# A change to a kernel

A Trainium2 kernel in Tile for eight cores. Each change is traced through the code before it is run; then its result is given, and at the end why.

## The inputs

From the reference program:

~~~python
kernel_name = 'mk_hybrid_d1_jaxref_r8_0e3858'
~~~

The reference program's inputs, by name, type and shape, before any split over the cores:

~~~text
L0_attn_a_hidden_states: bfloat16 [4, 1024, 128]
L0_attn_a_Wq: bfloat16 [128, 128]
L0_attn_a_bq: bfloat16 [128]
L0_attn_a_Wk: bfloat16 [128, 128]
L0_attn_a_bk: bfloat16 [128]
L0_attn_a_Wv: bfloat16 [128, 128]
L0_attn_a_bv: bfloat16 [128]
L0_attn_a_Wo: bfloat16 [128, 128]
L0_attn_a_bo: bfloat16 [128]
L0_attn_b_Wq: bfloat16 [128, 128]
L0_attn_b_bq: bfloat16 [128]
L0_attn_b_Wk: bfloat16 [128, 128]
L0_attn_b_bk: bfloat16 [128]
L0_attn_b_Wv: bfloat16 [128, 128]
L0_attn_b_bv: bfloat16 [128]
L0_attn_b_Wo: bfloat16 [128, 128]
L0_attn_b_bo: bfloat16 [128]
L0_ffn_gate_w: bfloat16 [32, 128]
L0_ffn_gate_bias: bfloat16 [32]
L0_ffn_expert_gate: bfloat16 [32, 64, 128]
L0_ffn_expert_up: bfloat16 [32, 64, 128]
L0_ffn_expert_down: bfloat16 [32, 128, 64]
L0_ffn_shared_gate: bfloat16 [128, 128]
L0_ffn_shared_up: bfloat16 [128, 128]
L0_ffn_shared_down: bfloat16 [128, 128]
~~~

## The kernel

This version passes the check below.

~~~python
from contextlib import ExitStack
import numpy as np
import ml_dtypes
import concourse.bass as bass
import concourse.tile as tile
from concourse import mybir
from concourse.libnrt import (
    PhysicalAddress,
    get_dma_mask_from_physical,
    logical_to_physical_core_id,
)
from concourse.kernels.custom_comms.operand import DstId, remote_transfer
F32 = mybir.dt.float32
F32R = mybir.dt.float32r
BF16 = mybir.dt.bfloat16
F16 = mybir.dt.float16
I32 = mybir.dt.int32
ACT = mybir.ActivationFunctionType
ALU = mybir.AluOpType
AX = mybir.AxisListType
NC = 8
S, E = 1024, 128
OWN = 512
LH, RH = 25, 9
NK = LH + OWN + RH
QB = 86
NB = 6
SCALE = 8.0 ** -0.5
NEG = -1e30
def input_shard_spec():
    return {"L0_attn_a_hidden_states": (("core_a", "core_b"), None, None)}
def _block(b):
    nq = min(QB, OWN - QB * b)
    return nq, nq + LH + RH
def _mask_table():
    m = np.zeros((2, QB, NB, 128), np.float32)
    for hf in range(2):
        for b in range(NB):
            nq, nk = _block(b)
            i = hf * OWN + QB * b + np.arange(nq)[:, None]
            j = hf * OWN + QB * b - LH + np.arange(nk)[None, :]
            cs = i // 10 * 10
            ce = np.minimum(cs + 10, S)
            ok = ((j >= cs) & (j < ce)) | ((j >= i - 25) & (j < cs))
            ok &= (j >= 0) & (j < S)
            m[hf, :nq, b, :nk] = np.where(ok, 0.0, NEG)
    return m.reshape(2, QB, NB * 128).astype(ml_dtypes.bfloat16)
def _const_f32():
    c = np.zeros((128, 132), np.float32)
    c[:, :128] = np.eye(128)
    for j in range(4):
        c[:, 128 + j] = (np.arange(128) // 8) % 4 == j
    return c
def _selector():
    m = np.zeros((32, 16, 128), np.float16)
    for pr in range(16):
        m[2 * pr, pr, 0:64] = 1
        m[2 * pr + 1, pr, 64:128] = 1
    return m.reshape(32, 16 * 128)
def kernel(tc, ins, outs):
    nc = tc.nc
    out = outs[0]
    g = lambda k: ins["L0_" + k]
    V, A, P, T = nc.vector, nc.scalar, nc.gpsimd, nc.tensor
    pid = nc.partition_id()
    hf = pid % 2
    x_in = g("attn_a_hidden_states")
    mask_d = nc.inline_tensor(_mask_table(), name="mask_tab")
    sel_d = nc.inline_tensor(_selector(), name="selector")
    cf_d = nc.inline_tensor(_const_f32(), name="const_f32")
    with (
        nc.allow_low_precision(reason="fp16/bf16 operands with fp32 accumulation"),
        nc.allow_non_contiguous_dma(reason="small bias loads"),
        tc.tile_pool(name="const", bufs=1) as cp,
        tc.tile_pool(name="work", bufs=2) as wp,
        tc.tile_pool(name="big", bufs=1) as bp,
        tc.tile_pool(name="rot3", bufs=3) as rp,
        tc.tile_pool(name="epool", bufs=5) as ep,
        tc.tile_pool(name="dram", bufs=2, space=bass.MemoryType.DRAM) as dp,
        tc.tile_pool(name="ps_s", bufs=3, space=bass.MemoryType.PSUM) as pss,
        tc.tile_pool(name="ps_m", bufs=1, space=bass.MemoryType.PSUM) as psm,
        tc.tile_pool(name="ps_a", bufs=1, space=bass.MemoryType.PSUM) as psa,
        ExitStack() as ctx,
    ):
        xs = bp.tile([128, OWN], F16, name="xs")
        xr = bp.tile([128, OWN], F16, name="xr")
        gas = [bp.tile([128, 8, 2, E], BF16, name=f"ga{hx}") for hx in range(2)]
        ctx.enter_context(tc.manual_schedule())
        xo = cp.tile([128, 4, E], BF16, name="xo")
        nc.sync.dma_start(
            out=xo[:].rearrange("p (h t) e -> p h (t e)", h=2),
            in_=x_in[0, bass.ds(hf * OWN, OWN), :].rearrange("(h p t) e -> p h (t e)", h=2, t=2))
        xh = cp.tile([LH + RH, E], BF16, name="xh")
        cf = cp.tile([128, 132], F32, name="cf")
        nc.scalar.dma_start(out=cf[:], in_=cf_d[:, :])
        nc.scalar.dma_start(out=xh[:], in_=x_in[0, OWN - LH:OWN + RH, :])
        ident = cf[:, 0:128]
        hms = cf[:, 128:132]
        nhalf = cp.tile([128, 8], F32, name="nhalf")
        V.memset(nhalf[:], -0.5)
        idb = cp.tile([128, 128], BF16, name="idb")
        wT, wn = {}, {}
        small = ("attn_a_Wk", "attn_a_Wv", "attn_a_Wq", "attn_a_Wo",
                 "ffn_gate_w", "ffn_shared_gate", "ffn_shared_up", "ffn_shared_down",
                 "attn_b_Wq", "attn_b_Wk", "attn_b_Wv", "attn_b_Wo")
        def load_w(eng, k):
            w = cp.tile([g(k).shape[0], 128], BF16, name=k + "_n")
            eng.dma_start(out=w[:], in_=g(k)[:, :])
            wn[k] = w
        load_w(nc.gpsimd, small[0])
        load_w(nc.scalar, small[1])
        load_w(nc.gpsimd, small[2])
        mk = cp.tile([QB, NB, 128], BF16, name="mk")
        nc.scalar.dma_start(
            out=mk[:],
            in_=mask_d[bass.ds(hf, 1), :, :].rearrange("o q (b k) -> (o q) b k", b=NB))
        bcol_b = cp.tile([128, 4], BF16, name="bcol_b")
        bcols = ("attn_a_bq", "attn_a_bv", "attn_b_bq", "attn_b_bk")
        nc.sync.dma_start(out=bcol_b[:, 0:1], in_=g(bcols[0])[:].unsqueeze(1))
        brow = cp.tile([128, 3, 128], BF16, name="brow")
        brows = ("attn_a_bo", "attn_b_bo", "attn_b_bv")
        dperm = dp.tile([16, 128, 2, 64], BF16, name="dperm")
        for s in range(2):
            nc.sync.dma_start(
                out=dperm[:, :, s], in_=g("ffn_expert_down").rearrange("(e s) h i -> s e h i", s=2)[s])
        egT = cp.tile([128, 16, 128], BF16, name="egT")
        nc.sync.dma_start_transpose(
            egT[:].rearrange("p e i -> p (e i)"), g("ffn_expert_gate").rearrange("e i h -> (e i) h"))
        euT = cp.tile([128, 16, 128], BF16, name="euT")
        nc.sync.dma_start_transpose(
            euT[:].rearrange("p e i -> p (e i)"), g("ffn_expert_up").rearrange("e i h -> (e i) h"))
        edT = cp.tile([128, 16, 128], BF16, name="edT")
        nc.sync.dma_start_transpose(
            edT[:].rearrange("p e h -> p (e h)"), dperm[:].rearrange("e h s i -> (e h) (s i)"))
        gb_b = cp.tile([128, 32], BF16, name="gb_b")
        sel = cp.tile([32, 16, 128], F16, name="sel_w")
        def late_loads():
            load_w(nc.gpsimd, small[3])
            nc.gpsimd.dma_start(out=bcol_b[:, 1:2], in_=g(bcols[1])[:].unsqueeze(1))
            nc.gpsimd.dma_start(out=brow[:, 0], in_=g(brows[0])[:].unsqueeze(0).to_broadcast([128, 128]))
            for k in small[4:]:
                load_w(nc.gpsimd, k)
            for i, k in list(enumerate(brows))[1:]:
                nc.gpsimd.dma_start(out=brow[:, i], in_=g(k)[:].unsqueeze(0).to_broadcast([128, 128]))
            nc.gpsimd.dma_start(out=gb_b[:], in_=g("ffn_gate_bias")[:].unsqueeze(0).to_broadcast([128, 32]))
            nc.gpsimd.dma_start(out=sel[:].rearrange("e p k -> e (p k)"), in_=sel_d[:, :])
            for i in range(2, 4):
                nc.gpsimd.dma_start(out=bcol_b[:, i:i + 1], in_=g(bcols[i])[:].unsqueeze(1))
        def transpose_w(keys, dts):
            ps = psm.tile([128, 512], F32, name="m")
            pb = ps[:].bitcast(BF16)
            for i, k in enumerate(keys):
                n = g(k).shape[0]
                T.transpose(pb[:, 128 * i:128 * i + n], wn[k][:], idb[:n, :n])
            for i, (k, dt) in enumerate(zip(keys, dts)):
                n = g(k).shape[0]
                w = cp.tile([128, n], dt, name=k)
                V.tensor_copy(w[:], pb[:, 128 * i:128 * i + n])
                wT[k] = w
        def ln_stats(src, n, t):
            st = wp.tile([128, 4, 6], F32, name="ln_st")
            mv = wp.tile([128, 4, 2], F32, name="ln_mv", bufs=4)
            for i in range(t):
                V.bn_stats(st[:n, i], src[:n, i])
            for i in range(t):
                V.bn_aggr(mv[:n, i], st[:n, i])
            rr = wp.tile([128, 4], F32, name="ln_rr", bufs=4)
            P.tensor_scalar(rr[:n, :t], mv[:n, :t, 1], 1e-5, 1.0, ALU.add, ALU.mult)
            P.tensor_tensor(rr[:n, :t], rr[:n, :t], nhalf[:n, :t], ALU.pow)
            return mv, rr
        def ln_apply(dst, src, n, t, mvrr):
            mv, rr = mvrr
            for i in range(t):
                V.tensor_scalar(dst[:n, i], src[:n, i], mv[:n, i, 0:1], rr[:n, i:i + 1],
                                ALU.subtract, ALU.mult)
        def small_ps():
            return psm.tile([128, 512], F32, name="m")
        def slot_ps():
            return pss.tile([128, 2, 512], F32, name="s")[:, 0]
        def moe_pre(xin, hx, bank=small_ps):
            src = xin[:, 2 * hx:2 * hx + 2]
            st = ln_stats(src, 128, 2)
            yield
            xl = wp.tile([128, 2, E], F32, name="xl_m")
            ln_apply(xl, src, 128, 2, st)
            ps = bank()
            for t in range(2):
                T.transpose(ps[:, 128 * t:128 * t + 128], xl[:, t], ident)
            xT32 = wp.tile([128, 256], F32, name="xT32")
            V.tensor_copy(xT32[:], ps[:, 0:256])
            xT16 = wp.tile([128, 256], F16, name="xT16")
            A.copy(xT16[:], ps[:, 0:256])
            yield xT16
            pl = bank()
            for t in range(2):
                T.matmul(pl[:, 32 * t:32 * t + 32], lhsT=xT32[:, 128 * t:128 * t + 128], rhs=gw[:],
                         start=True, stop=True, skip_group_check=True)
            th = wp.tile([128, 2, 32], F32, name="th")
            A.activation(th[:].rearrange("p t e -> p (t e)"), pl[:, 0:64], ACT.Tanh, scale=0.5)
            yield
            ch = wp.tile([128, 2, 32], F32, name="ch")
            V.scalar_tensor_tensor(out=ch[:], in0=th[:], scalar=0.5,
                                   in1=gbh[:].unsqueeze(1).to_broadcast([128, 2, 32]), op0=ALU.mult, op1=ALU.add)
            sco = wp.tile([128, 2, 32], F32, name="sco")
            P.tensor_scalar(sco[:], th[:], 0.5, 0.5, ALU.mult, ALU.add)
            mx = wp.tile([128, 2, 4, 8], F32, name="mx")
            for t in range(2):
                for gr in range(4):
                    V.max(mx[:, t, gr], ch[:, t, 8 * gr:8 * gr + 8])
            gs = wp.tile([128, 2, 8], F32, name="gs")
            V.memset(gs[:], -3e38)
            yield
            V.tensor_tensor(gs[:, :, 0:4].unsqueeze(3), mx[:, :, :, 0:1], mx[:, :, :, 1:2], ALU.add)
            gm = wp.tile([128, 2, 8], F32, name="gm")
            for t in range(2):
                V.max(gm[:, t], gs[:, t])
            gsel = wp.tile([128, 2, 4], F32, name="gsel")
            V.tensor_tensor(gsel[:], gs[:, :, 0:4], gm[:, :, 1:2].to_broadcast([128, 2, 4]), ALU.is_ge)
            mkd = wp.tile([128, 2, 32], F32, name="mkd")
            V.tensor_tensor(mkd[:].rearrange("p t (g e) -> p (t g) e", g=4),
                            ch[:].rearrange("p t (g e) -> p (t g) e", g=4),
                            gsel[:].rearrange("p t g -> p (t g)").unsqueeze(2).to_broadcast([128, 8, 8]),
                            ALU.mult)
            m8 = wp.tile([128, 2, 8], F32, name="m8")
            rep = wp.tile([128, 2, 32], F32, name="rep")
            for t in range(2):
                V.max(m8[:, t], mkd[:, t])
            for t in range(2):
                V.match_replace(rep[:, t], m8[:, t], mkd[:, t], -1e30)
            wk = wp.tile([128, 2, 32], F32, name="wk")
            sm = wp.tile([128, 2], F32, name="sm")
            for t in range(2):
                V.scalar_tensor_tensor(out=wk[:, t], in0=rep[:, t], scalar=-1e29, in1=sco[:, t],
                                       op0=ALU.is_lt, op1=ALU.mult, accum_out=sm[:, t:t + 1])
            V.tensor_scalar(sm[:], sm[:], 1e-20, 0.4, ALU.add, ALU.mult)
            V.reciprocal(sm[:], sm[:])
            for t in range(2):
                V.tensor_scalar(wk[:, t], wk[:, t], sm[:, t:t + 1], None, ALU.mult)
            yield
            pw = bank()
            for t in range(2):
                T.transpose(pw[0:32, 128 * t:128 * t + 128], wk[:, t], ident)
            wTs = wp.tile([32, 256], F16, name="wTs")
            V.tensor_copy(wTs[:], pw[0:32, 0:256])
            yield src, xT16, wTs
        def last(gen):
            for r in gen:
                pass
            return r
        def moe_hidden():
            return (wp.tile([128, 17, 256], F16, name="H"), wp.tile([128, 16, 256], F16, name="wB"))
        def w_dma(wTs, wB):
            wd = dp.tile([32, 256], F16, name="wd")
            nc.sync.dma_start(out=wd[:], in_=wTs[:])
            for s in range(2):
                nc.sync.dma_start(
                    out=wB[64 * s:64 * s + 64],
                    in_=wd[:].rearrange("(e s) t -> s e t", s=2)[s].unsqueeze(0).to_broadcast([64, 16, 256]))
        def w_pe(wTs, wB, k):
            sc = pss.tile([128, 2, 512], F32, name="s")
            for i in range(4):
                T.matmul(sc[:, i // 2, 256 * (i % 2):256 * (i % 2) + 256], lhsT=sel[:, 4 * k + i], rhs=wTs[:],
                         start=True, stop=True, skip_group_check=True)
            A.copy(wB[:, 4 * k:4 * k + 4].rearrange("p a b -> p (a b)"), sc[:].rearrange("p a b -> p (a b)"))
        def slot_mm(xT16, pp, evac):
            sc = pss.tile([128, 2, 512], F32, name="s")
            n = 2 if pp < 8 else 1
            for kk, (we, ws) in enumerate(((egT, sgT), (euT, suT))):
                for i in range(n):
                    lhsT = we[:, 2 * pp + i] if pp < 8 else ws[:]
                    T.matmul(sc[:, kk, 256 * i:256 * i + 256], lhsT=lhsT, rhs=xT16[:],
                             start=True, stop=True, skip_group_check=True)
            a = wp.tile([128, 512], F16, name="silu", bufs=6)
            A.activation(a[:, 0:256 * n], sc[:, 0, 0:256 * n], ACT.Silu)
            up = sc[:, 1, 0:256 * n]
            if evac:
                ub = wp.tile([128, 512], F16, name="up", bufs=6)
                A.copy(ub[:, 0:256 * n], up)
                up = ub[:, 0:256 * n]
            return a[:, 0:256 * n], up
        def slot_hu(H, pp, au):
            hp = H[:, 2 * pp:2 * pp + au[0].shape[1] // 256].rearrange("p a b -> p (a b)")
            V.tensor_tensor(hp, *au, ALU.mult)
        def moe_mul(eng, H, wB, pp):
            hp = H[:, 2 * pp:2 * pp + 2].rearrange("p a b -> p (a b)")
            eng.tensor_tensor(hp, hp, wB[:, 2 * pp:2 * pp + 2].rearrange("p a b -> p (a b)"), ALU.mult)
        def moe_down(H, acc, prs):
            for pr in prs:
                for t in range(2):
                    T.matmul(acc[:, 128 * t:128 * t + 128], lhsT=H[:, pr, 128 * t:128 * t + 128],
                             rhs=(edT[:, pr] if pr < 16 else sdT[:]),
                             start=(pr == 16 and t == 0), stop=(pr == 15), skip_group_check=True)
        def moe_out(dst, acc, src):
            V.tensor_tensor(dst[:].rearrange("p t e -> p (t e)"), acc[:, 0:256],
                            src.rearrange("p t e -> p (t e)"), ALU.add)
        def step(gen, n=1):
            for _ in range(n):
                r = next(gen, None)
            return r
        xlh = bp.tile([128, 1, E], F32, name="xl_h")
        xl = bp.tile([128, 4, E], F32, name="xl_a")
        st = ln_stats(xo, 128, 4)
        sth = ln_stats(xh[:].unsqueeze(1), LH + RH, 1)
        late_loads()
        V.tensor_copy(idb[:], ident)
        bcol = cp.tile([128, 4], F32, name="bcol")
        bqs = cp.tile([128, 1], F32, name="bqs")
        gbh = cp.tile([128, 32], F32, name="gbh")
        V.tensor_copy(bcol[:, 0:1], bcol_b[:, 0:1])
        transpose_w(small[0:3], [F32] * 3)
        ln_apply(xl, xo, 128, 4, st)
        ln_apply(xlh, xh[:].unsqueeze(1), LH + RH, 1, sth)
        xT = bp.tile([128, NK], F32, name="xT_a")
        pt = pss.tile([128, 2, 512], F32, name="s")
        for t in range(4):
            T.transpose(pt[:, 0, 128 * t:128 * t + 128], xl[:, t], ident)
        T.transpose(pt[:, 1, 0:LH + RH], xlh[:LH + RH, 0], ident[:LH + RH, :LH + RH])
        V.tensor_copy(xT[:, LH:LH + OWN].rearrange("f (h p t) -> f h t p", h=2, t=2),
                      pt[:, 0].rearrange("f (h t p) -> f h t p", h=2, t=2))
        A.copy(xT[:, 0:LH], pt[:, 1, 0:LH])
        A.copy(xT[:, LH + OWN:], pt[:, 1, LH:LH + RH])
        kT = bp.tile([128, NK], F32, name="kT_a")
        pk = pss.tile([128, 2, 512], F32, name="s")
        T.matmul(pk[:, 0], lhsT=wT["attn_a_Wk"][:], rhs=xT[:, 0:512], start=True, stop=True)
        T.matmul(pk[:, 1, 0:NK - 512], lhsT=wT["attn_a_Wk"][:], rhs=xT[:, 512:], start=True, stop=True)
        A.copy(kT[:, 0:512], pk[:, 0])
        A.copy(kT[:, 512:], pk[:, 1, 0:NK - 512])
        qm = bp.tile([128, 4, OWN], F32, name="qm_a")
        pq = pss.tile([128, 2, 512], F32, name="s")
        T.matmul(pq[:, 0], lhsT=wT["attn_a_Wq"][:], rhs=xT[:, LH:LH + OWN], start=True, stop=True)
        q32 = bp.tile([128, OWN], F32, name="q32_a")
        V.tensor_scalar(q32[:], pq[:, 0], bcol[:, 0:1], SCALE, ALU.add, ALU.mult)
        for j in range(4):
            V.tensor_scalar(qm[:, j], q32[:], hms[:, j:j + 1], None, ALU.mult)
        vb = bp.tile([128, NB, 16, 10], F32R, name="vb_a")
        on = cp.tile([128, NB, 16, 2], F32, name="ones_a")
        vp = bp.tile([128, 8, 4, 160], F16, name="vp")
        P.memset(vp[:].rearrange("p a b c -> p (a b c)"), 0.0)
        V.memset(on[:].rearrange("p b h d -> p (b h d)"), 1.0)
        V.tensor_copy(vb[:, :, :, 8:10], on[:])
        pv = pss.tile([128, 2, 512], F32, name="s")
        for b in range(NB):
            nq, nk = _block(b)
            T.matmul(pv[:nk, b // 4, 128 * (b % 4):128 * (b % 4) + 128], lhsT=xT[:, QB * b:QB * b + nk],
                     rhs=wT["attn_a_Wv"][:], start=True, stop=True, skip_group_check=True)
        for b0, b1, i in ((0, 4, 0), (4, 5, 1), (5, 6, 1)):
            nk = _block(b0)[1]
            c0 = 128 * (b0 % 4)
            V.tensor_copy(vb[:nk, b0:b1, :, 0:8].rearrange("p b h d -> p (b h) d"),
                          pv[:nk, i, c0:c0 + 128 * (b1 - b0)].rearrange("p (h d) -> p h d", d=8))
        oT = bp.tile([128, OWN], F32, name="oT_a")
        pes, os_ = {}, {}
        def a_qk(b):
            nq, nk = _block(b)
            q0 = QB * b
            pes[b] = wp.tile([128, 4, 4 * QB], F32R, name="pe")
            sc = [pss.tile([128, 2, 512], F32, name="s") for _ in range(2)]
            for j in range(4):
                for gg in range(4):
                    T.matmul(sc[gg // 2][:nk, gg % 2, j * nq:(j + 1) * nq],
                             lhsT=kT[32 * gg:32 * gg + 32, q0:q0 + nk],
                             rhs=qm[32 * gg:32 * gg + 32, j, q0:q0 + nq],
                             start=(j == 0), stop=False, skip_group_check=True)
            for gg in range(4):
                T.matmul(sc[gg // 2][:nk, gg % 2, 0:4 * nq], lhsT=mk[:nq, b, 0:nk],
                         rhs=idb[:nq, 0:nq].unsqueeze(1).to_broadcast([nq, 4, nq]),
                         start=False, stop=True, skip_group_check=True)
            for gp in range(2):
                A.activation(pes[b][:nk, 2 * gp:2 * gp + 2, 0:4 * nq], sc[gp][:nk, :, 0:4 * nq], ACT.Exp)
        def a_pv(b):
            nq, nk = _block(b)
            acc = psa.tile([128, 512], F32, name="a")
            for h in range(16):
                hw = min(16, h + 8)
                T.matmul(acc[:nq, h * 10:hw * 10],
                         lhsT=pes[b][:nk, h // 4, (h % 4) * nq:(h % 4 + 1) * nq],
                         rhs=vb[:nk, b, h:hw, :].rearrange("p h d -> p (h d)"),
                         start=True, stop=True, skip_group_check=True)
            av = acc[:nq, 0:160].rearrange("p (h d) -> p h d", d=10)
            rc = wp.tile([128, 16, 1], F32, name="rc")
            V.reciprocal(rc[:nq], av[:, :, 8:9])
            os_[b] = wp.tile([128, 16, 8], F32, name="o_a")
            V.tensor_tensor(os_[b][:nq], av[:, :, 0:8], rc[:nq].to_broadcast([nq, 16, 8]), ALU.mult)
        def a_tr(b):
            nq, nk = _block(b)
            pt = psm.tile([128, 512], F32, name="m")
            T.transpose(pt[:, 0:nq], os_[b][:nq].rearrange("p h d -> p (h d)"), ident[:nq, :nq])
            V.tensor_scalar(oT[:, QB * b:QB * b + nq], pt[:, 0:nq], bcol[:, 1:2], None, ALU.add)
        x1 = bp.tile([128, 4, E], F32, name="x1")
        def a_wo(hx):
            ps = psm.tile([128, 512], F32, name="m")
            for t in range(2):
                lhsT = oT[:].rearrange("f (h p t) -> f h t p", h=2, t=2)[:, hx, t]
                T.matmul(ps[:, 128 * t:128 * t + 128], lhsT=lhsT, rhs=wT["attn_a_Wo"][:],
                         start=True, stop=True, skip_group_check=True)
            V.tensor_tensor(x1[:, 2 * hx:2 * hx + 2].rearrange("p t e -> p (t e)"), ps[:, 0:256],
                            xb[:, 2 * hx:2 * hx + 2].rearrange("p t e -> p (t e)"), ALU.add)
        a_qk(0)
        transpose_w(small[3:4], [F32])
        a_qk(1)
        a_pv(0)
        xb = bp.tile([128, 4, E], F32, name="xb")
        P.tensor_tensor(xb[:], xo[:], brow[:, 0:1].to_broadcast([128, 4, 128]), ALU.add)
        for b in range(2, NB):
            a_qk(b)
            if b == 2:
                V.tensor_copy(bcol[:, 1:4], bcol_b[:, 1:4])
                V.tensor_scalar(bqs[:], bcol[:, 2:3], SCALE, None, ALU.mult)
                V.tensor_scalar(gbh[:], gb_b[:], 0.5, None, ALU.add)
            a_tr(b - 2)
            a_pv(b - 1)
            if b == 3:
                transpose_w(small[4:], [F32] + [BF16] * 6 + [F32])
                sgT, suT, sdT, gw = (wT["ffn_" + k] for k in ("shared_gate", "shared_up", "shared_down", "gate_w"))
            if b == 4:
                a_wo(0)
                p0 = moe_pre(x1, 0)
                step(p0)
        a_tr(NB - 2)
        xT0 = step(p0)
        a_pv(NB - 1)
        step(p0, 2)
        a_tr(NB - 1)
        a_wo(1)
        cc = ctx.enter_context(tc.collective(
            replica_groups=[list(range(NC))], sems=3, shared_outs=[xr[:], gas[0][:], gas[1][:]]))
        x2 = bp.tile([128, 4, E], F32, name="x2")
        x2b = bp.tile([128, 4, E], F32, name="x2b")
        qb = bp.tile([128, 4, OWN], F16, name="qm_b")
        kb = bp.tile([128, 2, OWN], F16, name="kT_b")
        def b_v(si, t0, n, ps):
            V.tensor_tensor(
                vp[:, 4 * si + t0:4 * si + t0 + n].rearrange("p t g (j c) -> p t (g j) c", c=40)[:, :, :, 0:8],
                ps.rearrange("p (t h d) -> p t h d", t=n, d=8),
                brow[:, 2].rearrange("p (h d) -> p h d", d=8).unsqueeze(1).to_broadcast([128, n, 16, 8]), ALU.add)
        def b_own(hx):
            c = slice(256 * hx, 256 * hx + 256)
            P.tensor_tensor(x2b[:, 2 * hx:2 * hx + 2], x2[:, 2 * hx:2 * hx + 2],
                            brow[:, 1:2].to_broadcast([128, 2, 128]), ALU.add)
            st = ln_stats(x2[:, 2 * hx:2 * hx + 2], 128, 2)
            yield
            xl = wp.tile([128, 2, E], F32, name="xl_m")
            ln_apply(xl, x2[:, 2 * hx:2 * hx + 2], 128, 2, st)
            ps = psm.tile([128, 512], F32, name="m")
            for t in range(2):
                T.transpose(ps[:, 128 * t:128 * t + 128], xl[:, t], ident)
            V.tensor_copy(xs[:, c], ps[:, 0:256])
            yield
            ps = pss.tile([128, 2, 512], F32, name="s")
            T.matmul(ps[:, 0, 0:256], lhsT=wT["attn_b_Wq"][:], rhs=xs[:, c], start=True, stop=True, skip_group_check=True)
            T.matmul(ps[:, 1, 0:256], lhsT=wT["attn_b_Wk"][:], rhs=xs[:, c], start=True, stop=True, skip_group_check=True)
            for t in range(2):
                T.matmul(ps[:, 0, 256 + 128 * t:384 + 128 * t], lhsT=xs[:, c][:, 128 * t:128 * t + 128],
                         rhs=wT["attn_b_Wv"][:], start=True, stop=True, skip_group_check=True)
            q16 = wp.tile([128, 256], F16, name="q16")
            A.activation(q16[:], ps[:, 0, 0:256], ACT.Identity, bias=bqs[:], scale=SCALE)
            A.activation(kb[:, 0, c], ps[:, 1, 0:256], ACT.Identity, bias=bcol[:, 3:4])
            for j in range(4):
                V.tensor_scalar(qb[:, j, c], q16[:], hms[:, j:j + 1], None, ALU.mult)
            b_v(0, 2 * hx, 2, ps[:, 0, 256:512])
            yield
        def moe_first(p0, p1, xT0):
            h0, h1 = moe_hidden(), moe_hidden()
            m0, m1 = {}, {}
            def a0(*pps):
                for pp in pps:
                    m0[pp] = slot_mm(xT0, pp, pp in (0, 1, 2, 3, 4, 5))
            def b0(*pps):
                for pp in pps:
                    slot_hu(h0[0], pp, m0[pp])
            step(p1)
            a0(8, 0)
            step(p0)
            a0(1)
            xT1 = step(p1)
            b0(8, 0)
            a0(2)
            step(p1)
            w_dma(step(p0)[2], h0[1])
            b0(1)
            a0(3, 4)
            step(p1)
            a0(5)
            step(p1)
            b0(2, 3)
            wTs1 = step(p1)[2]
            a0(6)
            b0(4, 5)
            a0(7)
            b0(6)
            m1[8] = slot_mm(xT1, 8, False)
            b0(7)
            for i in range(8):
                m1[i] = slot_mm(xT1, i, False)
                slot_hu(h1[0], (8, *range(8))[i], m1[(8, *range(8))[i]])
                moe_mul(P if i % 2 == 0 else V, *h0, i)
                if i in (1, 2, 3, 4):
                    w_pe(wTs1, h1[1], i - 1)
                if i >= 4:
                    moe_mul(P if i in (5, 6) else V, *h1, i - 4)
            slot_hu(h1[0], 7, m1[7])
            for i in range(4, 8):
                moe_mul(P if i == 4 else V, *h1, i)
            return h0, h1
        def moe_end(h, src, dst):
            acc = psa.tile([128, 512], F32, name="a")
            moe_down(h[0], acc, (16, *range(16)))
            moe_out(dst, acc, src)
        h0, h1 = moe_first(p0, moe_pre(x1, 1), xT0)
        moe_end(h0, x1[:, 0:2], x2[:, 0:2])
        o0, o1 = b_own(0), b_own(1)
        step(o0)
        moe_end(h1, x1[:, 2:4], x2[:, 2:4])
        step(o1)
        step(o0, 2)
        def send():
            for arm in tc.SwitchCoreId([mybir.EngineType.Pool], n=256):
                dst = logical_to_physical_core_id(arm.logical ^ 1, arm.node_id_4, trn_type="TRN2")
                pa = PhysicalAddress.from_phys(dst)
                mask = get_dma_mask_from_physical(arm.pa.phys, dst)
                cc.remote_dma_fused([remote_transfer(
                    dst_ids=[DstId(rid=pa.rid, pnc=pa.pnc)], dma_engine_mask=mask,
                    remote_sem=cc.sems[0].sem, src=xs[:], dst=xr[:])])
                cc.wait_inc(cc.sems[0], bin(mask).count("1"), acquire=[xr[:]])
        def kv_partner():
            ps = pss.tile([128, 2, 512], F32, name="s")
            T.matmul(ps[:, 0], lhsT=wT["attn_b_Wk"][:], rhs=xr[:], start=True, stop=True)
            for t in range(4):
                T.matmul(ps[:, 1, 128 * t:128 * t + 128], lhsT=xr[:, 128 * t:128 * t + 128],
                         rhs=wT["attn_b_Wv"][:], start=True, stop=True, skip_group_check=True)
            A.activation(kb[:, 1], ps[:, 0], ACT.Identity, bias=bcol[:, 3:4])
            b_v(1, 0, 4, ps[:, 1])
        units = [(qh, kt) for qh in range(2) for kt in range(8)]
        NU = len(units)
        es, ss, dns, pns, oaccs = {}, {}, {}, {}, {}
        x3 = bp.tile([128, 4, E], F32, name="x3")
        def qk(m):
            qh, kt = units[m // 2]
            p, si, t = m % 2, kt // 4, kt % 4
            if p == 0:
                es[m // 2] = ep.tile([128, 2, 2, 2, 2, 256], BF16, name="e")
            sc = [pss.tile([128, 2, 512], F32, name="s") for _ in range(2)]
            for jx in range(2):
                for gg in range(4):
                    T.matmul(sc[gg // 2][:, gg % 2, 256 * jx:256 * jx + 256],
                             lhsT=kb[32 * gg:32 * gg + 32, si, 128 * t:128 * t + 128],
                             rhs=qb[32 * gg:32 * gg + 32, 2 * p + jx, 256 * qh:256 * qh + 256],
                             start=True, stop=True, skip_group_check=True)
            for gp in range(2):
                A.activation(es[m // 2][:, p, gp].rearrange("p i j q -> p i (j q)"), sc[gp][:], ACT.Exp)
        def den(m):
            n, p = m // 2, m % 2
            if p == 0:
                dns[n] = psm.tile([128, 512], F32, name="m")
            for i in range(8):
                gp, gi, jx = i // 4, i // 2 % 2, i % 2
                T.matmul(dns[n][:, 0:256], lhsT=idb[:], rhs=es[n][:, p, gp, gi, jx],
                         start=(p == 0 and i == 0), stop=(p == 1 and i == 7))
            if p == 1:
                rcp = rp.tile([128, 256], BF16, name="rcp")
                dsb = rp.tile([128, 256], F32, name="dsb")
                V.tensor_copy(dsb[:], dns[n][:, 0:256])
                V.reciprocal(rcp[:], dsb[:])
                pns[n] = es[n][:].bitcast(F16)
                for u in range(4):
                    dst = pns[n][:, u // 2, u % 2].rearrange("p i j q -> p (i j) q")
                    src = es[n][:, u // 2, u % 2].rearrange("p i j q -> p (i j) q")
                    for eng, lo, hi in {2: ((V, 0, 2), (P, 2, 4)), 3: ((P, 0, 4),)}.get(u, ((V, 0, 4),)):
                        eng.tensor_tensor(dst[:, lo:hi], src[:, lo:hi],
                                          rcp[:].unsqueeze(1).to_broadcast([128, hi - lo, 256]), ALU.mult)
        def pv(n):
            qh, kt = units[n]
            if kt == 0:
                oaccs[qh] = psa.tile([128, 512], F32, name="a")
            for j in range(4):
                for gg in range(4):
                    T.matmul(oaccs[qh][32 * gg:32 * gg + 32, 0:256],
                             lhsT=vp[:, kt, gg, 32 * j:32 * j + 32], rhs=pns[n][:, j // 2, gg // 2, gg % 2, j % 2],
                             start=(kt == 0 and j == 0), stop=(kt == 7 and j == 3), skip_group_check=True)
            if kt == 7:
                obs[qh] = wp.tile([128, 256], F32, name="ob")
                V.tensor_copy(obs[qh][:], oaccs[qh][:, 0:256])
        obs = {}
        def wo(qh):
            ps = slot_ps()
            for t in range(2):
                T.matmul(ps[:, 128 * t:128 * t + 128], lhsT=obs[qh][:, 128 * t:128 * t + 128],
                         rhs=wT["attn_b_Wo"][:], start=True, stop=True, skip_group_check=True)
            V.tensor_tensor(x3[:, 2 * qh:2 * qh + 2].rearrange("p t e -> p (t e)"), ps[:, 0:256],
                            x2b[:, 2 * qh:2 * qh + 2].rearrange("p t e -> p (t e)"), ALU.add)
        qk(0)
        step(o1)
        for m in range(2 * NU):
            if m == 0:
                step(o1)
                send()
            if m == 7:
                kv_partner()
            if m + 1 < 2 * NU:
                qk(m + 1)
            if m % 2 == 0 and m >= 6:
                pv(m // 2 - 3)
            den(m)
            if m == 21:
                wo(0)
                p0 = moe_pre(x3, 0, slot_ps)
            if m == 25:
                step(p0)
        xT0 = step(p0)
        pv(NU - 3)
        pv(NU - 2)
        step(p0)
        pv(NU - 1)
        step(p0)
        wo(1)
        ov = out.rearrange("b (c h p t) e -> p (b c) h (t e)", c=2, h=2, t=2)
        ys = [bp.tile([128, 2, E], BF16, name=f"y{hx}") for hx in range(2)]
        def gather(hx):
            return cc.remote_dma_broadcast_einops(gas[hx][:], ys[hx][:], remote_sem=cc.sems[1 + hx],
                                                  repeat="R p t e -> S p R t e")
        def store(hx, inc):
            cc.wait_inc(cc.sems[1 + hx], inc, acquire=[gas[hx][:]])
            nc.sync.dma_start(out=ov[:, :, hx], in_=gas[hx][:].rearrange("p r t e -> p r (t e)"))
        h0, h1 = moe_first(p0, moe_pre(x3, 1, slot_ps), xT0)
        moe_end(h0, x3[:, 0:2], ys[0])
        i0 = gather(0)
        moe_end(h1, x3[:, 2:4], ys[1])
        i1 = gather(1)
        store(0, i0)
        store(1, i1)
~~~

## The check

Each version is built for the chip and then run in the instruction-level simulator with its race detector on. The run must end, and the outputs must be finite and agree with the reference within bounds. A version can fail by a data race, a semaphore race, a deadlock, NaN or inf, wrong values, a read of memory that it has not written, or a refusal by the build. The simulator fills memory that was never written with NaN and refuses most reads of bytes that still belong to an earlier tile. Tile gives a tile its slot at its first write; tiles of one tag take their slots in the order in which the code first writes them, while other ready work may be reordered; a deadlock over slots is found when the kernel is built.

## Change 1, to the kernel above

~~~diff
--- before.py
+++ after.py
@@ -27,6 +27,7 @@
 NB = 6
 SCALE = 8.0 ** -0.5
 NEG = -1e30
+SAFE = 60.0
 def input_shard_spec():
     return {"L0_attn_a_hidden_states": (("core_a", "core_b"), None, None)}
 def _block(b):
@@ -46,10 +47,11 @@
             m[hf, :nq, b, :nk] = np.where(ok, 0.0, NEG)
     return m.reshape(2, QB, NB * 128).astype(ml_dtypes.bfloat16)
 def _const_f32():
-    c = np.zeros((128, 132), np.float32)
+    c = np.zeros((128, 148), np.float32)
     c[:, :128] = np.eye(128)
     for j in range(4):
         c[:, 128 + j] = (np.arange(128) // 8) % 4 == j
+    c[:, 132:] = np.arange(128)[:, None] // 8 == np.arange(16)
     return c
 def _selector():
     m = np.zeros((32, 16, 128), np.float16)
@@ -91,7 +93,7 @@
             out=xo[:].rearrange("p (h t) e -> p h (t e)", h=2),
             in_=x_in[0, bass.ds(hf * OWN, OWN), :].rearrange("(h p t) e -> p h (t e)", h=2, t=2))
         xh = cp.tile([LH + RH, E], BF16, name="xh")
-        cf = cp.tile([128, 132], F32, name="cf")
+        cf = cp.tile([128, 148], F32, name="cf")
         nc.scalar.dma_start(out=cf[:], in_=cf_d[:, :])
         nc.scalar.dma_start(out=xh[:], in_=x_in[0, OWN - LH:OWN + RH, :])
         ident = cf[:, 0:128]
@@ -99,6 +101,9 @@
         nhalf = cp.tile([128, 8], F32, name="nhalf")
         V.memset(nhalf[:], -0.5)
         idb = cp.tile([128, 128], BF16, name="idb")
+        hblk = cp.tile([128, 16], BF16, name="hblk")
+        ones = cp.tile([128, 1], F32, name="ones")
+        V.memset(ones[:], 1.0)
         wT, wn = {}, {}
         small = ("attn_a_Wk", "attn_a_Wv", "attn_a_Wq", "attn_a_Wo",
                  "ffn_gate_w", "ffn_shared_gate", "ffn_shared_up", "ffn_shared_down",
@@ -173,6 +178,31 @@
             for i in range(t):
                 V.tensor_scalar(dst[:n, i], src[:n, i], mv[:n, i, 0:1], rr[:n, i:i + 1],
                                 ALU.subtract, ALU.mult)
+        def safe_heads(sq_q, sq_k, bank):
+            nq, n = len(sq_q), len(sq_q) + len(sq_k)
+            ps = bank()
+            for i, sq in enumerate((*sq_q, *sq_k)):
+                T.matmul(ps[:, 16 * i:16 * i + 16], lhsT=sq, rhs=hblk[:], start=True, stop=True, skip_group_check=True)
+            mx = wp.tile([128, 2, 16], F32, name="sh_mx")
+            for i, (lo, hi) in enumerate(((0, nq), (nq, n))):
+                V.tensor_reduce(mx[:, i], ps[:, 16 * lo:16 * hi].rearrange("p (t h) -> p h t", h=16),
+                                axis=AX.X, op=ALU.max)
+            yield
+            ps = bank()
+            for i in range(2):
+                T.transpose(ps[0:16, 128 * i:128 * i + 128], mx[:, i], ident)
+            m2 = wp.tile([16, 2], F32, name="sh_m2")
+            V.tensor_reduce(m2[:], ps[0:16, 0:256].rearrange("h (a t) -> h a t", a=2), axis=AX.X, op=ALU.max)
+            ok = wp.tile([16, 1], F32, name="sh_ok")
+            V.tensor_scalar(ok[:], m2[:, 0:1], m2[:, 1:2], SAFE * SAFE, ALU.mult, ALU.is_le)
+            yield
+            ps = bank()
+            T.matmul(ps[0:1, 0:1], lhsT=ok[:], rhs=ones[0:16], start=True, stop=True)
+            cnt = wp.tile([1, 1], I32, name="sh_cnt")
+            V.tensor_copy(cnt[:], ps[0:1, 0:1])
+            yield cnt
+        def unsafe(cnt):
+            return nc.values_load(cnt[0:1, 0:1], min_val=0, max_val=16) < 16
         def small_ps():
             return psm.tile([128, 512], F32, name="m")
         def slot_ps():
@@ -186,8 +216,8 @@
             ps = bank()
             for t in range(2):
                 T.transpose(ps[:, 128 * t:128 * t + 128], xl[:, t], ident)
-            xT32 = wp.tile([128, 256], F32, name="xT32")
-            V.tensor_copy(xT32[:], ps[:, 0:256])
+            xT32 = wp.tile([128, 2, 256], F32, name="xT32")[:, 0]
+            V.tensor_copy(xT32, ps[:, 0:256])
             xT16 = wp.tile([128, 256], F16, name="xT16")
             A.copy(xT16[:], ps[:, 0:256])
             yield xT16
@@ -303,6 +333,7 @@
         sth = ln_stats(xh[:].unsqueeze(1), LH + RH, 1)
         late_loads()
         V.tensor_copy(idb[:], ident)
+        V.tensor_copy(hblk[:], cf[:, 132:148])
         bcol = cp.tile([128, 4], F32, name="bcol")
         bqs = cp.tile([128, 1], F32, name="bqs")
         gbh = cp.tile([128, 32], F32, name="gbh")
@@ -325,13 +356,17 @@
         T.matmul(pk[:, 1, 0:NK - 512], lhsT=wT["attn_a_Wk"][:], rhs=xT[:, 512:], start=True, stop=True)
         A.copy(kT[:, 0:512], pk[:, 0])
         A.copy(kT[:, 512:], pk[:, 1, 0:NK - 512])
+        sqk = wp.tile([128, NK], BF16, name="sq_b", bufs=3)
+        A.activation(sqk[:], kT[:], ACT.Square)
         qm = bp.tile([128, 4, OWN], F32, name="qm_a")
         pq = pss.tile([128, 2, 512], F32, name="s")
         T.matmul(pq[:, 0], lhsT=wT["attn_a_Wq"][:], rhs=xT[:, LH:LH + OWN], start=True, stop=True)
-        q32 = bp.tile([128, OWN], F32, name="q32_a")
-        V.tensor_scalar(q32[:], pq[:, 0], bcol[:, 0:1], SCALE, ALU.add, ALU.mult)
+        q32 = bp.tile([128, 4, E], F32, name="x3")[:].rearrange("p t e -> p (t e)")
+        V.tensor_scalar(q32, pq[:, 0], bcol[:, 0:1], SCALE, ALU.add, ALU.mult)
         for j in range(4):
-            V.tensor_scalar(qm[:, j], q32[:], hms[:, j:j + 1], None, ALU.mult)
+            V.tensor_scalar(qm[:, j], q32, hms[:, j:j + 1], None, ALU.mult)
+        sqq = wp.tile([128, NK], BF16, name="sq_b", bufs=3)
+        A.activation(sqq[:, 0:OWN], q32, ACT.Square)
         vb = bp.tile([128, NB, 16, 10], F32R, name="vb_a")
         on = cp.tile([128, NB, 16, 2], F32, name="ones_a")
         vp = bp.tile([128, 8, 4, 160], F16, name="vp")
@@ -379,13 +414,45 @@
             av = acc[:nq, 0:160].rearrange("p (h d) -> p h d", d=10)
             rc = wp.tile([128, 16, 1], F32, name="rc")
             V.reciprocal(rc[:nq], av[:, :, 8:9])
-            os_[b] = wp.tile([128, 16, 8], F32, name="o_a")
+            if b not in os_:
+                os_[b] = wp.tile([128, 16, 8], F32, name="o_a")
             V.tensor_tensor(os_[b][:nq], av[:, :, 0:8], rc[:nq].to_broadcast([nq, 16, 8]), ALU.mult)
         def a_tr(b):
             nq, nk = _block(b)
             pt = psm.tile([128, 512], F32, name="m")
             T.transpose(pt[:, 0:nq], os_[b][:nq].rearrange("p h d -> p (h d)"), ident[:nq, :nq])
             V.tensor_scalar(oT[:, QB * b:QB * b + nq], pt[:, 0:nq], bcol[:, 1:2], None, ALU.add)
+        def a_exact(blocks):
+            for b in blocks:
+                nq, nk = _block(b)
+                q0 = QB * b
+                pes[b] = wp.tile([128, 17, 256], F16, name="H")[:].rearrange("k a b -> k (a b)").bitcast(F32R)
+                pes[b] = pes[b][:, 0:16 * QB].rearrange("k (g q) -> k g q", g=4)
+                os_[b] = wp.tile([128, 2, E], F32, name="xl_m")[:, 0].rearrange("p (h d) -> p h d", d=8)
+                for gp in range(2):
+                    sc = pss.tile([128, 2, 512], F32, name="s")
+                    for i in range(2):
+                        r = 32 * (2 * gp + i)
+                        for j in range(4):
+                            T.matmul(sc[:nq, i, 128 * j:128 * j + nk], lhsT=qm[r:r + 32, j, q0:q0 + nq],
+                                     rhs=kT[r:r + 32, q0:q0 + nk], start=(j == 0), stop=False, skip_group_check=True)
+                    for i in range(2):
+                        T.matmul(sc[:nq, i].rearrange("q (j k) -> q j k", j=4)[:, :, 0:nk], lhsT=idb[:nq, 0:nq],
+                                 rhs=mk[:nq, b, 0:nk].unsqueeze(1).to_broadcast([nq, 4, nk]),
+                                 start=False, stop=True, skip_group_check=True)
+                    sv = sc[:nq].rearrange("q i (j k) -> q (i j) k", j=4)[:, :, 0:nk]
+                    mx = wp.tile([128, 8], F32, name="ax_mx")
+                    V.tensor_reduce(mx[:nq], sv, axis=AX.X, op=ALU.max)
+                    pq = wp.tile([128, 16, 256], F16, name="wB")[:, 0:8].bitcast(F32)
+                    V.tensor_tensor(pq[:nq, :, 0:nk], sv, mx[:nq].unsqueeze(2).to_broadcast([nq, 8, nk]), ALU.subtract)
+                    A.activation(pq[:nq, :, 0:nk], pq[:nq, :, 0:nk], ACT.Exp)
+                    for i in range(2):
+                        pt = psm.tile([128, 512], F32, name="m")
+                        for j in range(4):
+                            T.transpose(pt[:nk, j * nq:(j + 1) * nq], pq[:nq, 4 * i + j, 0:nk], ident[:nq, :nq])
+                        V.tensor_copy(pes[b][:nk, 2 * gp + i, 0:4 * nq], pt[:nk, 0:4 * nq])
+                a_pv(b)
+                a_tr(b)
         x1 = bp.tile([128, 4, E], F32, name="x1")
         def a_wo(hx):
             ps = psm.tile([128, 512], F32, name="m")
@@ -398,6 +465,9 @@
         a_qk(0)
         transpose_w(small[3:4], [F32])
         a_qk(1)
+        sh = safe_heads([sqq[:, 128 * i:128 * i + 128] for i in range(4)],
+                        [sqk[:, c:c + 128] for c in (0, 128, 256, 384, NK - 128)], small_ps)
+        step(sh)
         a_pv(0)
         xb = bp.tile([128, 4, E], F32, name="xb")
         P.tensor_tensor(xb[:], xo[:], brow[:, 0:1].to_broadcast([128, 4, 128]), ALU.add)
@@ -412,7 +482,11 @@
             if b == 3:
                 transpose_w(small[4:], [F32] + [BF16] * 6 + [F32])
                 sgT, suT, sdT, gw = (wT["ffn_" + k] for k in ("shared_gate", "shared_up", "shared_down", "gate_w"))
+            if b in (2, 3):
+                cnt = step(sh)
             if b == 4:
+                with tc.If(unsafe(cnt)):
+                    a_exact((0, 1, 2))
                 a_wo(0)
                 p0 = moe_pre(x1, 0)
                 step(p0)
@@ -421,6 +495,8 @@
         a_pv(NB - 1)
         step(p0, 2)
         a_tr(NB - 1)
+        with tc.If(unsafe(cnt)):
+            a_exact((3, 4, 5))
         a_wo(1)
         cc = ctx.enter_context(tc.collective(
             replica_groups=[list(range(NC))], sems=3, shared_outs=[xr[:], gas[0][:], gas[1][:]]))
@@ -428,6 +504,7 @@
         x2b = bp.tile([128, 4, E], F32, name="x2b")
         qb = bp.tile([128, 4, OWN], F16, name="qm_b")
         kb = bp.tile([128, 2, OWN], F16, name="kT_b")
+        qs16 = bp.tile([128, OWN], F16, name="qs_b")
         def b_v(si, t0, n, ps):
             V.tensor_tensor(
                 vp[:, 4 * si + t0:4 * si + t0 + n].rearrange("p t g (j c) -> p t (g j) c", c=40)[:, :, :, 0:8],
@@ -452,11 +529,11 @@
             for t in range(2):
                 T.matmul(ps[:, 0, 256 + 128 * t:384 + 128 * t], lhsT=xs[:, c][:, 128 * t:128 * t + 128],
                          rhs=wT["attn_b_Wv"][:], start=True, stop=True, skip_group_check=True)
-            q16 = wp.tile([128, 256], F16, name="q16")
-            A.activation(q16[:], ps[:, 0, 0:256], ACT.Identity, bias=bqs[:], scale=SCALE)
+            q16 = qs16[:, c]
+            A.activation(q16, ps[:, 0, 0:256], ACT.Identity, bias=bqs[:], scale=SCALE)
             A.activation(kb[:, 0, c], ps[:, 1, 0:256], ACT.Identity, bias=bcol[:, 3:4])
             for j in range(4):
-                V.tensor_scalar(qb[:, j, c], q16[:], hms[:, j:j + 1], None, ALU.mult)
+                V.tensor_scalar(qb[:, j, c], q16, hms[:, j:j + 1], None, ALU.mult)
             b_v(0, 2 * hx, 2, ps[:, 0, 256:512])
             yield
         def moe_first(p0, p1, xT0):
@@ -534,11 +611,8 @@
         NU = len(units)
         es, ss, dns, pns, oaccs = {}, {}, {}, {}, {}
         x3 = bp.tile([128, 4, E], F32, name="x3")
-        def qk(m):
-            qh, kt = units[m // 2]
-            p, si, t = m % 2, kt // 4, kt % 4
-            if p == 0:
-                es[m // 2] = ep.tile([128, 2, 2, 2, 2, 256], BF16, name="e")
+        def b_scores(qh, kt, p):
+            si, t = kt // 4, kt % 4
             sc = [pss.tile([128, 2, 512], F32, name="s") for _ in range(2)]
             for jx in range(2):
                 for gg in range(4):
@@ -546,6 +620,46 @@
                              lhsT=kb[32 * gg:32 * gg + 32, si, 128 * t:128 * t + 128],
                              rhs=qb[32 * gg:32 * gg + 32, 2 * p + jx, 256 * qh:256 * qh + 256],
                              start=True, stop=True, skip_group_check=True)
+            return sc
+        def b_pv(acc, pn, kt):
+            for j in range(4):
+                for gg in range(4):
+                    T.matmul(acc[32 * gg:32 * gg + 32, 0:256],
+                             lhsT=vp[:, kt, gg, 32 * j:32 * j + 32], rhs=pn[:, j // 2, gg // 2, gg % 2, j % 2],
+                             start=(kt == 0 and j == 0), stop=(kt == 7 and j == 3), skip_group_check=True)
+        def b_exact(qh):
+            acc = psa.tile([128, 512], F32, name="a")
+            for kt in range(8):
+                mx = wp.tile([128, 2, 256], F32, name="xT32")
+                sa = []
+                for p in range(2):
+                    sc = b_scores(qh, kt, p)
+                    sv = wp.tile([128, 17, 256], F16, name="H")[:, 0:16].bitcast(F32)
+                    sv = sv.rearrange("k a b -> k (a b)").rearrange("k (h q) -> k h q", q=256)
+                    for gp in range(2):
+                        A.copy(sv[:, 4 * gp:4 * gp + 4], sc[gp][:].rearrange("k i (j q) -> k (i j) q", j=2))
+                    V.tensor_reduce(mx[:, p], sv.rearrange("k h q -> k q h"), axis=AX.X, op=ALU.max)
+                    sa.append(sv)
+                V.tensor_tensor(mx[:, 0], mx[:, 0], mx[:, 1], ALU.max)
+                e = ep.tile([128, 2, 2, 2, 2, 256], BF16, name="e")
+                for p in range(2):
+                    V.tensor_tensor(sa[p], sa[p], mx[:, 0:1].to_broadcast([128, 8, 256]), ALU.subtract)
+                    A.activation(e[:, p].rearrange("k b c d q -> k (b c d) q"), sa[p], ACT.Exp)
+                ev = e[:].rearrange("k a b c d q -> k (a b c d) q")
+                V.tensor_reduce(mx[:, 0], ev.rearrange("k h q -> k q h"), axis=AX.X, op=ALU.add)
+                rcp = rp.tile([128, 256], BF16, name="rcp")
+                V.reciprocal(rcp[:], mx[:, 0])
+                pn = e[:].bitcast(F16)
+                V.tensor_tensor(pn.rearrange("k a b c d q -> k (a b c d) q"), ev,
+                                rcp[:].unsqueeze(1).to_broadcast([128, 16, 256]), ALU.mult)
+                b_pv(acc, pn, kt)
+            V.tensor_copy(obs[qh][:], acc[:, 0:256])
+        def qk(m):
+            qh, kt = units[m // 2]
+            p = m % 2
+            if p == 0:
+                es[m // 2] = ep.tile([128, 2, 2, 2, 2, 256], BF16, name="e")
+            sc = b_scores(qh, kt, p)
             for gp in range(2):
                 A.activation(es[m // 2][:, p, gp].rearrange("p i j q -> p i (j q)"), sc[gp][:], ACT.Exp)
         def den(m):
@@ -572,11 +686,7 @@
             qh, kt = units[n]
             if kt == 0:
                 oaccs[qh] = psa.tile([128, 512], F32, name="a")
-            for j in range(4):
-                for gg in range(4):
-                    T.matmul(oaccs[qh][32 * gg:32 * gg + 32, 0:256],
-                             lhsT=vp[:, kt, gg, 32 * j:32 * j + 32], rhs=pns[n][:, j // 2, gg // 2, gg % 2, j % 2],
-                             start=(kt == 0 and j == 0), stop=(kt == 7 and j == 3), skip_group_check=True)
+            b_pv(oaccs[qh], pns[n], kt)
             if kt == 7:
                 obs[qh] = wp.tile([128, 256], F32, name="ob")
                 V.tensor_copy(obs[qh][:], oaccs[qh][:, 0:256])
@@ -601,7 +711,19 @@
             if m % 2 == 0 and m >= 6:
                 pv(m // 2 - 3)
             den(m)
+            if m == 9:
+                sqs = []
+                for src in (kb[:, 0], kb[:, 1], qs16[:]):
+                    sq = wp.tile([128, NK], BF16, name="sq_b", bufs=3)
+                    P.tensor_tensor(sq[:, 0:OWN], src, src, ALU.mult)
+                    sqs.append([sq[:, 128 * i:128 * i + 128] for i in range(4)])
+            if m == 13:
+                sh = safe_heads(sqs[2], sqs[0] + sqs[1], slot_ps)
+            if m in (13, 15, 17):
+                cnt = step(sh)
             if m == 21:
+                with tc.If(unsafe(cnt)):
+                    b_exact(0)
                 wo(0)
                 p0 = moe_pre(x3, 0, slot_ps)
             if m == 25:
@@ -612,6 +734,8 @@
         step(p0)
         pv(NU - 1)
         step(p0)
+        with tc.If(unsafe(cnt)):
+            b_exact(1)
         wo(1)
         ov = out.rearrange("b (c h p t) e -> p (b c) h (t e)", c=2, h=2, t=2)
         ys = [bp.tile([128, 2, E], BF16, name=f"y{hx}") for hx in range(2)]
~~~

### Trace

1. The hunks in order.
 - `SAFE`; `cf` widens from 132 to 148 columns.
 - New `hblk` and `ones` in `const`.
 - `safe_heads` (tags `sh_mx`, `sh_m2`, `sh_ok`, `sh_cnt`, a PSUM bank from `bank()`) and `unsafe`.
 - `xT32` doubles to `[128, 2, 256]`.
 - `hblk` is filled; `sq_b` (3 slots) holds squares of `kT` and `q32`; `q32` moves to tag `x3`.
 - `a_pv` keeps a preset `os_[b]`; `a_exact` uses tags `H`, `xl_m`, `wB`, `ax_mx`, `s`, `m`, `a`, `rc`.
 - Guard steps run after `a_qk(1)` and at b = 2, 3; two `tc.If` blocks precede `a_wo(0)` and `a_wo(1)`.
 - `qs16` replaces `q16`; `b_scores` and `b_pv` are factored out; `b_exact` is new.
 - At m = 9 the squares, at 13, 15, 17 the guard, at 21 and after the loop the `tc.If` blocks.

2. Space, in bytes per partition. `const`: xo 1024, xh 256, cf 592, twelve `_n` weights 3072, mk 1536, brow 768, egT/euT/edT 12288, sel 4096, transposed weights 4224, ones_a 768, idb 256, the small ones about 384; sum 29264. `big`: xs, xr and the gathers 10240, xl_h and xl_a 2560, xT and kT 4368, qm_a 8192, vb 3840, vp 10240, oT and x1 4096, x2 and x2b 4096, qm_b 4096, kT_b 2048, x3 2048, y 1024, qs_b 1024; sum 57872. `work`: ln 448, xl_m 2048, xT32 4096, xT16 1024, router tiles 4096, wTs 1024, H 17408, wB 16384, silu and up 12288, pe 11008, rc and o_a 1152, ob 2048, sq_b 3 × 1092 = 3276, the sh/ax tiles about 512; sum about 76812. `rot3` 4608, `epool` 5 × 8192 = 40960. The total is about 209516. The Trainium skill's SBUF page leaves 224 − 16, about 208 KiB. Some 3.4 KB remain, and rounding to 32 bytes costs about 0.1 KB. It fits on this sum, though narrowly. PSUM stays 6 + 1 + 1 = 8 banks.

3. Does tag `x3`, one slot, close on itself? `q32` is read by the four `qm` multiplies and by the `ACT.Square`. The second `x3` tile is first written in `wo(0)`, long after. No reader of `q32` comes later; `a_exact` reads `qm`. Closed.

4. The guard's first use. `lhsT=sq` is [128,128], `rhs=hblk[:]` is [128,16], both BF16. With 4 query slices and 5 key slices the last column is 9 × 16 = 144. The last key slice is 418:546, which overlaps slice 384:512 and covers the end. Each group has `start=True` on disjoint columns and accumulates nothing, so cleared bits harm nobody. `hblk` is written by `V.tensor_copy(hblk[:], cf[:, 132:148])` before it. The reductions fill both rows of `mx`; two transposes give `ps[0:16, 0:256]`; `m2` is [16,2]; `ok` is 0 or 1; the product with `ones[0:16]` counts safe heads, at most 16. VectorE does the PSUM reads, and each instruction has one PSUM input.

5. Is `cnt` a real tile at each `unsafe`? The first `step(sh)` runs the norms, b = 2 the second segment, returning None, b = 3 the third, returning `cnt`. The `If` is at b = 4. In layer b, m = 13, 15, 17 do the same, and the `If` is at 21. `sh_cnt` has two slots and two tiles. Closed.

6. `a_exact` scores. For gp = 0, i = 0, r = 0: four matmuls of [32,nq] by [32,nk] into bank i at columns 0, 128, 256, 384; `start` only at j = 0. By the PSUM page of the Trainium skill the first clears the bank's bits and the others overwrite clear columns. The mask matmul adds `mk[q,k]` over the same columns; its output runs 4 × 120 = 480 elements. Could two row tiles meet in one bank? Each bank gets one 32-row tile, r = 0 in bank 0 and 32 in bank 1 (64 and 96 at gp = 1). The mask matmul has 86 rows (82 in block 5); it spans row groups 0–2, and for r = 96 its rows lie outside tile 96. The same sequence stands in `a_qk`, with `gg = 3` followed by the mask of 86 rows in bank 1. A tile of 86 rows needs the full 128-row size, because sizes are 32, 64 or 128, so it includes group 3. It therefore shares rows with the earlier tile and is not an independent tile beside it.

7. `a_exact` softmax. `sv` is [nq,8,nk]; `pq` is 8 × 256 F16 as 8 × 128 F32, enough for nk = 120. Every query has its own key allowed, so the maximum is finite and masked entries give exp 0. The transposes put [nk,nq] at `j*nq`, at most 344 columns. `pes[b]` takes 1376 of the 2176 F32 words of `H`. Its index `h//4`, `(h%4)*nq` in `a_pv` matches.

8. Names rebound in Python whether or not the branch runs: `pes[0..2]` and `os_[0..2]` in the first `If`, `pes[3..5]` and `os_[3..5]` in the second. Does the main path read them afterwards? At b = 4, `a_tr(2)` and `a_pv(3)` stand before the `If`; later come `a_pv(4)`, `a_tr(3)` and up. `a_wo(0)` reads oT columns 0–255, and blocks 0–2 cover 0–257. The second `If` follows `a_tr(5)`. Nothing reads a tile that only the branch wrote.

9. Slots in those branches. `m` is taken and freed four times per block, then by `a_tr`; no open user of `m` stands across either `If`. `xl_m`, at the second: `p0`'s `xl` was consumed by its transposes. `H` and `wB` are not yet held. No cycle.

10. `b_exact(0)` at m = 21. `obs[0]` is created by `pv(7)` at m = 20, since 20/2 − 3 = 7. `psa` is free: `oaccs[1]` starts at m = 22. `e` has 5 slots: `qk(22)` has already taken es[11], so es[8], es[9], es[10], es[11] are live, and es[7] was last read by `pv(7)`. One slot is free. Does the second trip need another? Its `e` reuses the slot released by the previous `b_pv`; slots come from a pool of free ones, and nothing inside waits for `pv(8)` beyond the branch. Closed, with the thinnest margin of the change.

11. Within a trip: `H` twice, for `sa[0]` and `sa[1]`, both last read by the Exp; the next trip's copies run on the same ScalarE later. `s` tiles free after the copies. Softmax here is over the 16 heads, as `den` sums over p, gp, gi, jx; `sv` order is 4·gp + 2·i + j, equal to the order of `e[:, p]`. `rcp` multiplies in place into the F16 view, element on element. `b_pv` uses `kt == 0` and `kt == 7` as before.

12. `b_exact(1)`: all `pv` are done, and `p0` has already used its `xT32` in the gate matmuls. `obs[1]` exists from `pv(15)`. `wo(1)` reads it after.

13. Squares at m = 9. `kb[:, 1]` is written by `kv_partner()` at m = 7, `kb[:, 0]` and `qs16` by both `b_own` generators, the last at m = 0. All are SBUF, so GpSimd may read them. 12 slices × 16 = 192 columns. `sq_b`'s first two tiles are dead by then.

14. Control flow: each branch holds only compute, no DMA or remote wait, so cores may diverge without missing a semaphore from a partner. How `values_load` and `tc.If` are built under `manual_schedule` and inside the collective is not printed; no printed line contradicts it.

15. Weighing: no fault was found. The riskiest new access is `b_exact(0)`'s `e` tile with one free slot of five, closed by `pv(m // 2 - 3)` at m = 20 having released es[7]. Next is the space margin of about 3.4 KB. The forecast is that the version passes.

Verdict before the run: it passes the check (chance of passing: 77 in 100).

### Result

The version deadlocked.

~~~text
concourse.bass_interp.DeadlockException: Deadlock detected!
Tile e_2935 (needed by I-2903, BassTileConditionalBlock from kernel.py::725) is waiting for a slot of tag 'e' (without tag= or offset=, a tile's tag is its name) of pool 'epool' (bufs=5); only 4 of that tag's slots are held (by e_2645, e_2719, e_2790, e_2859), but this control-flow block can't start until as many are free as its body uses.
If the tiles on a line above must be live at the same time, raise bufs= for their tag or give some of them another tag.
Core 0, ins I-3347, InstMatmult from kernel.py::697 deadlocked waiting for instruction I-3345, InstTensorCopy from kernel.py::656 to complete in instruction I-3347
Core 0, ins I-3347, InstMatmult from kernel.py::697 deadlocked waiting for instruction I-2903, BassTileConditionalBlock from kernel.py::725 to start in instruction I-3347
Core 0, ins I-3347, InstMatmult from kernel.py::697 deadlocked waiting for instruction I-3309, InstMatmult from kernel.py::619 to start in instruction I-3347
Core 0, ins I-3348, InstMatmult from kernel.py::697 deadlocked waiting for instruction I-3345, InstTensorCopy from kernel.py::656 to complete in instruction I-3348
Core 0, ins I-3348, InstMatmult from kernel.py::697 deadlocked waiting for instruction I-3347, InstMatmult from kernel.py::697 to start in instruction I-3348
Core 0, ins I-3348, InstMatmult from kernel.py::697 deadlocked waiting for instruction I-3309, InstMatmult from kernel.py::619 to start in instruction I-3348
Core 0, ins I-3349, InstTensorTensor from kernel.py::699 deadlocked waiting for instruction I-3348, InstMatmult from kernel.py::697 to complete in instruction I-3349
Core 0, ins I-3349, InstTensorTensor from kernel.py::699 deadlocked waiting for instruction I-3347, InstMatmult from kernel.py::697 to complete in instruction I-3349
[cut]
~~~

## Trying a fix

The message says that the block at line 725, `with tc.If(unsafe(cnt)):` round `b_exact(0)`, cannot start: `e` has 5 slots and 4 are held. Recounted at m = 21: `qk(22)` has written `es[11]`, while `pv(8)` to `pv(11)` still follow, so `es[8]` to `es[11]` are the four holders. `pv(7)` freed the fifth. The body's `e = ep.tile(...)` stands inside `for kt in range(8)`, making eight tiles; `e_2935` is the first. The block reserves its slots before starting, so one free slot is too few, although each trip needs one; its exact demand likely is 2 to 5. One repair is to cut that demand to one. Making the tile once before the loop does so without more SBUF. The other tags have their slots free at every block. The message's end is cut.

~~~diff
--- before.py
+++ after.py
@@ -629,4 +629,5 @@
                              start=(kt == 0 and j == 0), stop=(kt == 7 and j == 3), skip_group_check=True)
         def b_exact(qh):
+            e = ep.tile([128, 2, 2, 2, 2, 256], BF16, name="e")
             acc = psa.tile([128, 512], F32, name="a")
             for kt in range(8):
@@ -642,5 +643,4 @@
                     sa.append(sv)
                 V.tensor_tensor(mx[:, 0], mx[:, 0], mx[:, 1], ALU.max)
-                e = ep.tile([128, 2, 2, 2, 2, 256], BF16, name="e")
                 for p in range(2):
                     V.tensor_tensor(sa[p], sa[p], mx[:, 0:1].to_broadcast([128, 8, 256]), ALU.subtract)
~~~

One `e` tile per branch needs one slot, and 5 − 4 = 1 is free. Each trip's Exp rewrites it after the previous `b_pv` has read it, an order that Tile tracks within one tile. `es[12]` comes only at `qk(24)`, after the block. Space is unchanged. The remaining risk is a fault that the deadlock hid, in the last block or in the run itself; the slots of `H`, `xT32`, `rcp`, `s` and `a` count as free there. Chance of passing: 85 in 100.

The patched version passed the check.

The run confirms that one `e` tile per `b_exact` call lets the build finish and the check pass; the patched version was not run on a chip. It does not show the body's earlier demand, or whether the inputs took a branch. The patch cures the fault and keeps the whole guard. In return, each trip's Exp must wait for the previous trip's `b_pv` to read `e`.

## Why change 1 failed

The rule that decides the case comes from the message: a control-flow block starts only when enough slots of a tag are free for the tiles that its body takes. The demand is not simply the number of tiles written, since the patched body still writes sixteen `H` tiles and passes with the two slots of that tag.

Before the change every `e` tile was taken by `qk` outside any block, one slot at a time in code order, so a slot freed by one `pv` was enough for the next tile.

On a chip. The build stops while the instructions are being ordered, so no program exists and nothing reaches a chip.

The trace in hindsight. Step 10 failed. It counted correctly: four live tiles, one free. It then closed on "Its `e` reuses the slot released by the previous `b_pv`", treating the branch body like straight-line code that takes slots one at a time. A `tc.If` body is scheduled as one discrete unit, so outside `pv` calls cannot run within it to free more. That should have kept the one-slot margin open. Step 15 then called it closed by `pv` at m = 20, though that releases only one slot.

Step 9 used the same tile-by-tile reasoning for `a_exact`. Its conclusion is borne out by the patched version, not by the argument.

Step 2 omitted `xb`, 2048 bytes in `big`. The total becomes 211564 of about 212,800, leaving about 1,200 bytes before rounding rather than 3.4 KB; space is still not what stopped the build. Step 12 holds: all `pv` calls precede `b_exact(1)`.

To carry over. When a `tc.If` body takes tiles of a tag that a surrounding software pipeline also uses, count the slots still held at the block's start by tiles whose last reader is written after it, and do not assume that one free slot is enough because the body reuses it from trip to trip. A body that takes several tiles of the tag may need more slots free before it starts; one tile made before the body's loop and rewritten on each trip needs only one.
